# A change to a kernel

A Trainium2 kernel in raw Bass. Each change is traced through the code before it is run; then its result is given, and at the end why.

## The inputs

From the reference program:

~~~python
kernel_name = 'mk_gnn_ffn_d4_gnn_r32_e10b88'
~~~

The reference program's inputs, by name, type and shape:

~~~text
x: float32 [3125, 256]
src: int32 [53125]
dst: int32 [53125]
edge_attr_8: float32 [53125, 8]
edge_weight: float32 [53125]
L0_gnn_W: float32 [4, 256, 64]
L0_gnn_a_src: float32 [4, 64, 1]
L0_gnn_a_dst: float32 [4, 64, 1]
L0_ffn_router_w: float32 [8, 256]
L0_ffn_w1: float32 [8, 256, 256]
L0_ffn_b1: float32 [8, 256]
L0_ffn_w2: float32 [8, 256, 256]
L0_ffn_b2: float32 [8, 256]
L1_gnn_W_rel: float32 [256, 256]
L1_gnn_b_rel: float32 [256]
L1_gnn_W_root: float32 [256, 256]
L1_gnn_gamma: float32 [256]
L1_gnn_beta: float32 [256]
L1_ffn_W1: float32 [256, 1024]
L1_ffn_b1: float32 [1024]
L1_ffn_Wg: float32 [1024, 8]
L1_ffn_bg: float32 [8]
L1_ffn_Wd: float32 [8, 1024, 256]
L1_ffn_bd: float32 [8, 256]
L2_gnn_W1: float32 [256, 256]
L2_gnn_as1: float32 [256]
L2_gnn_ad1: float32 [256]
L2_gnn_b1: float32 [256]
L2_gnn_W2: float32 [256, 256]
L2_gnn_as2: float32 [256]
L2_gnn_ad2: float32 [256]
L2_gnn_b2: float32 [256]
L2_gnn_W3: float32 [256, 256]
L2_gnn_as3: float32 [256]
L2_gnn_ad3: float32 [256]
L2_gnn_b3: float32 [256]
L2_ffn_Wr: float32 [256, 8]
L2_ffn_br: float32 [8]
L2_ffn_ln_g: float32 [8, 256]
L2_ffn_ln_b: float32 [8, 256]
L2_ffn_W1: float32 [8, 256, 1024]
L2_ffn_b1: float32 [8, 1024]
L2_ffn_W2: float32 [8, 1024, 256]
L2_ffn_b2: float32 [8, 256]
L3_gnn_c1_w1: float32 [256, 256]
L3_gnn_c1_b1: float32 [256]
L3_gnn_c1_w2: float32 [256, 256]
L3_gnn_c1_b2: float32 [256]
L3_gnn_c1_g: float32 [256]
L3_gnn_c1_b: float32 [256]
L3_gnn_bn1_g: float32 [256]
L3_gnn_bn1_b: float32 [256]
L3_gnn_c2_w1: float32 [256, 256]
L3_gnn_c2_b1: float32 [256]
L3_gnn_c2_w2: float32 [256, 256]
L3_gnn_c2_b2: float32 [256]
L3_gnn_c2_g: float32 [256]
L3_gnn_c2_b: float32 [256]
L3_gnn_bn2_g: float32 [256]
L3_gnn_bn2_b: float32 [256]
L3_ffn_Wr: float32 [256, 8]
L3_ffn_br: float32 [8]
L3_ffn_W1: float32 [8, 256, 512]
L3_ffn_b1: float32 [8, 512]
L3_ffn_W2: float32 [8, 512, 256]
L3_ffn_b2: float32 [8, 256]
L3_ffn_gamma: float32 [256]
L3_ffn_beta: float32 [256]
~~~

## The kernel

This version passes the check below. Parts that the changes do not touch are left out, as marked.

~~~python
from contextlib import ExitStack
import concourse.bass as bass
from concourse import mybir
F32 = mybir.dt.float32
BF16 = mybir.dt.bfloat16
I32 = mybir.dt.int32
I16 = mybir.dt.int16
U16 = mybir.dt.uint16
ALU = mybir.AluOpType
ACT = mybir.ActivationFunctionType
AX_X = mybir.AxisListType.X
RMAX = bass.bass_isa.ReduceOp.max
PE, DVE, ACTIVATION = mybir.EngineType.PE, mybir.EngineType.DVE, mybir.EngineType.Activation
N, E, C = 3125, 53125, 256
P = 125
T = N // P
CH = E // P
KH = C // 128
GT = 5
# ... lines 20 to 27 stand in the diff
FIRSTS = 512
R_CH = CH // T
# ... lines 30 to 36 stand in the diff
SPANS = tuple((a, min(a + SPAN, N)) for a in range(0, N, SPAN))
LOOPED = 625
NX = 8
HEADS = 4
HO = C // HEADS
LN_EPS = 1e-5
class Phase:
    count = 0
    def __init__(self, nc):
# ... lines 46 to 58 left out
    def sb(self, name, shape, dt=F32):
        return self.stack.enter_context(self.nc.sbuf_tensor(self.tag + name, shape, dt))
    def psum(self, name, shape, dt=F32):
        return self.stack.enter_context(self.nc.psum_tensor(self.tag + name, shape, dt))
    def sem(self, name):
        self.sems.append(self.nc.alloc_semaphore(self.tag + name))
        return self.sems[-1]
# ... lines 66 to 71 left out
    def sb(self, name, shape, dt=F32):
        return self.stack.enter_context(self.nc.sbuf_tensor(self.name + "_" + name, shape, dt))
# ... lines 74 to 79 left out
class Steps:
    def __init__(self, eng, sem, base=0):
        self.eng, self.sem, self.base, self.n = eng, sem, base, 0
    def __call__(self, ins):
        self.n += 1
        ins.then_inc(self.sem, 1)
        self.eng.wait_ge(self.sem, self.base + self.n)
def tile(t):
    return bass.ds(t, 1)
# ... lines 89 to 92 left out
class Graph:
    def __init__(self, nc, stack):
        def sb(name, shape, dt=F32):
            return stack.enter_context(nc.sbuf_tensor(name, shape, dt))
        self.src = sb("src_col", [128, CH + PAD], I32)
        self.dst = sb("dst_col", [P, CH + PAD], I32)
        self.dstf = sb("dst_value", [P, CH + PAD])
        self.weight = sb("edge_weight_col", [P, CH + PAD])
        self.iota = sb("node_number", [P, N + WIN], I16)
        self.ident = sb("identity", [128, 128])
# ... lines 103 to 107 left out
    def blocks_of(self, nc, engine, j):
        _, values = nc.values_load_multi_w_load_instructions(self.blocks[0:1, tile(j), :].rearrange("p j k -> p (j k)"), engines=(engine,))
        before = nc.s_assert_within(values[TB], 0, CH * BLOCKS)
        found = []
        for s in range(TB):
            both = nc.s_assert_within(values[s], FIRSTS, FIRSTS * FIRSTS - 1)
            found.append((both % FIRSTS, both // FIRSTS, before))
            before = before + both // FIRSTS
        return found
    def tiles_of(self, nc, engine, r, n=1):
        _, values = nc.values_load_multi_w_load_instructions(self.tiles[0:1, bass.ds(r, n), :].rearrange("p r k -> p (r k)"), engines=(engine,))
# ... lines 119 to 121 left out
    def windows_of(self, eng, r):
        most = -(-N // WIN)
        first = eng.value_load(self.windows[0:1, 0, tile(r)], min_val=0, max_val=N - 1)
        count = eng.value_load(self.windows[0:1, 1, tile(r)], min_val=1, max_val=most)
        before = eng.value_load(self.windows[0:1, 2, tile(r)], min_val=0, max_val=most * ROUNDS)
        return first, count, before
def window_at(nc, first, w):
    at = nc.s_assert_within(first + w * WIN, 0, N - 1, skip_runtime_bounds_check_because="a round's last window starts at or before its last destination")
    return bass.ds(at, WIN)
def tile_at(nc, first, q):
    return nc.s_assert_within(first + q, 0, T - 1, skip_runtime_bounds_check_because="the tiles of a group end at its last tile")
def visit_after(nc, r, q, first, count, first_next):
    passed = (q + 1) // count
    at = (first + q + 1) * (1 - passed) + first_next * passed
    return (nc.s_assert_within(r + passed, 0, ROUNDS, skip_runtime_bounds_check_because="the visits of a group end with it"),
            nc.s_assert_within(at, 0, T - 1, skip_runtime_bounds_check_because="the tiles of a group end at its last tile"))
def turn_of(nc, v, n=2):
    return bass.ds(nc.s_assert_within(v % n, 0, n - 1, skip_runtime_bounds_check_because="a remainder by the number of turns"), 1)
def chunk_at(nc, c, n=1):
    return bass.ds(nc.s_assert_within(c, 0, CH + PAD - n, skip_runtime_bounds_check_because="the rounds of a block start at or before its last chunk"), n)
def load_graph(nc, g, src, dst, weight, x, X):
    with Phase(nc) as ph:
# ... lines 144 to 163 stand in the diff
        made = ph.sem("made")
        counted = ph.sem("counted")
        step = ph.sem("step")
        ends_ready = ph.sem("ends_ready")
        joined = ph.sem("joined")
        reached = ph.sem("reached")
        reach_turned = ph.sem("reach_turned")
        block = ph.block()
        @block.sync
        def _(sp):
            sp.wait_ge(cleared, 4)
            sp.dma_start(g.dst[:, 0:CH], dst).then_inc(loaded, 16)
            sp.dma_start(g.src[0:P, 0:CH], src).then_inc(loaded, 16)
            sp.dma_start(g.weight[:, 0:CH], weight).then_inc(loaded, 16)
            sp.dma_start(X[:], rows(x)).then_inc(x_loaded, 16)
            sp.wait_ge(x_loaded, 16)
        @block.gpsimd
        def _(pool):
            pool.memset(g.ident[:], 0.0).then_inc(made, 1)
            pool.wait_ge(made, 1)
            pool.affine_select(out=g.ident[:], in_=g.ident[:], compare_op=ALU.not_equal, fill=1.0, base=0,
# ... lines 185 to 191 stand in the diff
        @block.tensor
        def _(pe):
# ... lines 194 to 200 stand in the diff
        def _(dve):
            then = Steps(dve, step)
            dve.memset(g.src[:], 0).then_inc(cleared, 1)
            dve.memset(g.dst[:], 0).then_inc(cleared, 1)
            dve.memset(g.weight[:], 0.0).then_inc(cleared, 1)
            dve.memset(g.dstf[:], -1.0).then_inc(cleared, 1)
            then(dve.memset(g.zeros[:], 0.0))
            then(dve.memset(g.ones[:], 1.0))
            dve.wait_ge(cleared, 4)
            dve.wait_ge(loaded, 48)
            then(dve.tensor_copy(g.dstf[:, 0:CH], g.dst[:, 0:CH]))
            then(dve.tensor_copy(ends[:, 0], g.dstf[:, 0:CH]))
            then(dve.tensor_scalar(ends[:, 1], g.dstf[:, 0:CH], -1.0, float(N), ALU.mult, ALU.add))
            dve.sem_inc(ends_ready, 1)
            dve.wait_ge(counted, 3)
# ... lines 216 to 222 stand in the diff
                for h in range(2):
                    then(dve.tensor_tensor_reduce(out=scratch[:], in0=inside[:], in1=rank[:, h], scale=1.0,
# ... lines 225 to 231 stand in the diff
                then(dve.tensor_copy(q[:, 3, 1:n], q[:, 2, 0:n - 1]))
                a, b, s = 3, 4, 1
                while s < n:
                    then(dve.tensor_copy(q[:, b, 0:s], q[:, a, 0:s]))
                    then(dve.tensor_tensor(q[:, b, s:n], q[:, a, s:n], q[:, a, 0:n - s], ALU.add))
                    a, b, s = b, a, 2 * s
                then(dve.tensor_copy(total[:, 0:n], q[:, a, 0:n]))
            def divide_up(n, by, units, bits):
                then(dve.tensor_scalar(q[:, 1, 0:n], q[:, 1, 0:n], float(by - 1), float(by), ALU.add, ALU.max))
                then(dve.tensor_scalar(q[:, 1, 0:n], q[:, 1, 0:n], float((1 << bits) // by + 1), None, ALU.mult))
                then(dve.tensor_copy(qi[:, 0:n], q[:, 1, 0:n]))
# ... lines 243 to 252 stand in the diff
            then(dve.tensor_copy(g.blocks[:, :, TB:TB + 1], before[:].rearrange("p (j s) -> p j s", s=TB)[:, :, 0:1]))
            n = ROUNDS
            then(dve.tensor_reduce(round_ends[:], ends_all[0:1].rearrange("p h (r c) -> p h r c", r=n), AX_X, ALU.max))
            then(dve.tensor_tensor(q[:, 1, 0:n], round_ends[:, 0], round_ends[:, 1], ALU.add))
            then(dve.tensor_scalar(q[:, 1, 0:n], q[:, 1, 0:n], float(1 - N), None, ALU.add))
            then(dve.tensor_scalar(q[:, 0, 0:n], round_ends[:, 1], -1.0, float(N), ALU.mult, ALU.add))
            then(dve.tensor_copy(g.windows[0:1, 0, 0:n], q[:, 0, 0:n]))
            divide_up(n, WIN, g.windows[0:1, 1], bits=19)
            prefix(n, g.windows[0:1, 2])
            def tile_of(value, out):
                then(dve.tensor_scalar(q[:, 1, 0:n], value, 4195.0, None, ALU.mult))
# ... lines 264 to 269 left out
            then(dve.tensor_tensor(qi[:, 0:n], visits[:, 0:n], first[:, 0:n], ALU.subtract))
# ... lines 271 to 273 left out
            dve.wait_ge(counted, 4)
# ... lines 275 to 288 left out
    then(dve.scalar_tensor_tensor(out=var[:], in0=diff[:], scalar=0.25, in1=var[:], op0=ALU.mult, op1=ALU.add))
# ... lines 290 to 294 left out
def normalize(nc, g, X, XT, XN=None, unit_rows=False, twice=False, table=None, stored=None, ahead=()):
    with Phase(nc) as ph:
# ... lines 297 to 306 left out
        turned = ph.psum("turned", [128, GT, 512])
        stat = ph.sem("stat")
        step = ph.sem("step")
# ... lines 310 to 327 left out
        def _(dve):
# ... lines 329 to 335 left out
            if unit_rows:
                then(dve.tensor_tensor(b[:], rstd[:], rstd[:], ALU.mult))
                then(dve.tensor_tensor(b[:], b[:], var[:], ALU.mult))
                dve.tensor_scalar(b[:], b[:], float(C), None, ALU.mult).then_inc(var_ready, 1)
# ... lines 340 to 352 left out
            with dve.Fori(0, NG) as i:
                for k in range(GT):
# ... lines 355 to 358 left out
                    dve.tensor_scalar(slot[:, k], X[:, tile(t), :].rearrange("p a c -> p (a c)"), mean[:, tile(t)], rstd[:, tile(t)],
                                      ALU.subtract, ALU.mult).then_inc(slot_ready, 1)
        @block.scalar
        def _(act):
# ... lines 363 to 369 left out
            with act.Fori(0, NG) as i:
                for k in range(GT):
# ... lines 372 to 376 left out
                    act.activation(XT[:, :, nodes(i * GT + k)],
                                   turned[:, k, 0:KH * P].rearrange("p (h n) -> p h n", h=KH), ACT.Copy).then_inc(kept, 1)
# ... lines 379 to 401 left out
def project(nc, g, XT, weight, out, bias=None, relu=False, table=None, fold=(), att=None, loads=None, turn=1, last=True, ahead=()):
# ... lines 403 to 405 left out
    with Phase(nc) as ph:
# ... lines 407 to 411 left out
        acc = ph.psum("acc", [P, GT, 512])
# ... lines 413 to 420 left out
        stored = ph.sem("stored")
# ... lines 422 to 425 left out
        def _(sp):
# ... lines 427 to 434 left out
            if table:
# ... lines 436 to 440 left out
                sp.wait_ge(stored, 32 * NG * len(table))
        @block.vector
        def _(dve):
            dve.wait_ge(loaded, 16 * n_loads)
            then = Steps(dve, folded)
            at = width
# ... lines 447 to 453 left out
            def add(i, k):
                dve.wait_ge(multiplied, (i + 1) * GT + k + 1)
                dve.tensor_tensor(out[:, tile(i * GT + k), :].rearrange("p a c -> p (a c)"), acc[:, k, 0:width], b_all[:], ALU.add).then_inc(added, 1)
# ... lines 457 to 488 left out
        def _(act):
            act.sem_inc(kept, GT)
            if bias is None:
                with act.Fori(0, NG) as i:
                    for k in range(GT):
                        act.wait_ge(multiplied, (i + 1) * GT + k + 1)
                        act.activation(out[:, tile(i * GT + k), :].rearrange("p a c -> p (a c)"), acc[:, k, 0:full],
                                       ACT.Relu if relu else ACT.Copy).then_inc(kept, 1)
# ... lines 497 to 503 left out
class SumsLoads(Ahead):
    def __init__(self, nc, stack, name, weights):
        super().__init__(nc, stack, name)
        self.first = self.sb("first", [128, 2, T, GD])
        self.weights = weights
    def begin(self, sp):
        for n in range(2):
            sp.dma_start(self.first[:, n].rearrange("p h d -> p (h d)"), self.weights[n * ROWS:(n + 1) * ROWS, :]).then_inc(self.loaded, 16)
def aggregate(nc, g, weights, M, AT, loads, turn=1, last=True, ahead=()):
    with Phase(nc) as ph:
        heavy = (loads.first, ph.sb("second", [ROWS, 2, T, GD]))
        acc = ph.psum("acc", [128, 2, KH, 512])
# ... lines 516 to 526 left out
        def _(sp):
            def one(r, m):
                if m == 0:
                    sp.wait_ge(added, r * KH + KH)
                for n in range(2):
                    sp.dma_start(heavy[m][:, n].rearrange("p h d -> p (h d)"), weights[bass.ds((r * 2 + n) * ROWS, ROWS), :]).then_inc(loaded[m], 16)
# ... lines 533 to 541 left out
        def _(pe):
# ... lines 543 to 546 left out
            def one(r, i, m):
                pe.wait_ge(loaded[m], i * 32 + 32)
                for h in range(KH):
                    pe.wait_ge(kept, r * KH + h + 1)
                    for t in range(T):
                        last = pe.matmul(acc[:, m, h, 0:2 * GD], M[:, t, h * 128:(h + 1) * 128], heavy[m][0:P, :, t],
                                         start=(t == 0), stop=(t == T - 1))
                    last.then_inc(added, 1)
            over_pairs(pe, one)
        @block.scalar
        def _(act):
            def one(r, i, m):
                for h in range(KH):
# ... lines 560 to 567 stand in the diff
        scaled = ph.sb("scaled", [P, CH + PAD])
# ... lines 569 to 761 stand in the diff
def attend_edges(nc, g, table, a_dst, dst_flat, dst_row, X):
    W = C + HEADS
    GE = R_CH * P
    AW = PARTS_OF * HEADS
    NP = len(PIECES)
    with Phase(nc) as ph:
        own = ph.sb("own", [P, CH], I32)
        own16 = ph.sb("own16", [P, CH], I16)
        node_i = ph.sb("node_i", [P, T], I32)
        node = ph.sb("node", [P, T])
        far = ph.sb("far", [P, GE], BF16)
        rest = ph.sb("rest", [P, T, HEADS])
        a_part = ph.sb("a_part", [P, T, PARTS_OF, HEADS], BF16)
        zero16 = ph.sb("zero16", [P, R_CH * AW], BF16)
        index = ph.sb("index", [128, SETS, R_CH], I32)
# ... lines 777 to 787 left out
        total = ph.sb("total", [P, T, W])
        den = ph.sb("den", [P, T, HEADS])
        acc = ph.psum("acc", [P, 2, 512])
# ... lines 791 to 795 left out
        counted = ph.sem("counted")
        setup = ph.sem("setup")
        step = ph.sem("step")
# ... lines 799 to 808 left out
        turned = ph.sem("turned")
# ... lines 810 to 834 left out
        def _(pool):
            pool.iota(node_i[:], pattern=[[P, T]], base=0, channel_multiplier=1).then_inc(counted, 1)
            def rows_of(r, m, lo, n):
                for k in range(lo, lo + n):
                    pool.indirect_dma_start(message[:, m, k, :], None, table,
                                            bass.IndirectOffsetOnAxis(ap=index[:, m, k:k + 1], axis=0)).then_inc(landed[m], 16)
# ... lines 841 to 856 left out
        def _(sp):
            sp.dma_start(own[:], dst_flat).then_inc(own_loaded, 16)
# ... lines 859 to 861 left out
            def one(r, i, m):
                sp.wait_ge(ends_done, r + 1)
                sp.dma_start(dst_all[:, m], dst_row[bass.ds(r * GE, GE)].partition_broadcast(128)).then_inc(dst_loaded[m], 16)
# ... lines 865 to 867 left out
        def _(act):
            def indices(r, m):
                act.copy(index[:, m], g.src[:, bass.ds(r * R_CH, R_CH)]).then_inc(index_ready, 1)
            def ends(r, t, v):
                act.wait_ge(from_used, v + 1)
                act.activation(far[:], dst_all[0:P, turn_of(nc, r, SETS)].rearrange("p a e -> p (a e)"), ACT.Abs, bias=node[:, tile(t)]).then_inc(far_ready, 1)
# ... lines 874 to 898 left out
            act.wait_ge(setup, 2)
# ... lines 900 to 907 left out
        def _(dve):
# ... lines 909 to 917 left out
            dve.tensor_copy(own16[:], own[:]).then_inc(row_made, 1)
            dve.wait_ge(counted, 1)
# ... lines 920 to 922 left out
            for n in range(PARTS_OF):
                value = a_dst if n == 0 else rest
# ... lines 925 to 930 left out
            def spreads(r, t, v):
                for s, (lo, n) in enumerate(PIECES):
                    dve.wait_ge(spread_used, v * NP + s + 1)
                    dve.tensor_tensor(spread[:, lo:lo + n], g.iota[:, nodes(t)].unsqueeze(1).to_broadcast([P, n, P]),
                                      g.dstf[:, bass.ds(r * R_CH + lo, n)].unsqueeze(2).to_broadcast([P, n, P]),
                                      ALU.is_equal).then_inc(spread_ready, 1)
# ... lines 937 to 947 left out
            def scales(r, m):
                then = Steps(dve, step, r * STEPS + 3)
                dve.wait_ge(turned, r + 1)
# ... lines 951 to 956 left out
                for lo, n in PIECES:
                    rows_of = message[0:P, m, lo:lo + n]
                    o = rows_of[:, :, 0:C].rearrange("p k (h o) -> p k h o", h=HEADS)
                    dve.tensor_tensor(o, o, rows_of[:, :, C:W].unsqueeze(3).to_broadcast([P, n, HEADS, HO]), ALU.mult).then_inc(scaled, 1)
# ... lines 961 to 995 left out
        def _(pe):
            pe.wait_ge(setup, 5 + 2 * PARTS_OF)
            def terms(r, m, own_tiles):
                first, count, before = own_tiles
                at = term[:, m, 0:R_CH * AW]
# ... lines 1001 to 1016 left out
            def one(r, i, m, coming):
# ... lines 1018 to 1022 left out
                with pe.Fori(0, count) as q:
                    v = before + q
                    at = acc[:, turn_of(nc, v), 0:W].rearrange("p a c -> p (a c)")
# ... lines 1026 to 1051 left out
def route(nc, g, logits, picks, weight, guard=None):
    K = len(picks)
    with Phase(nc) as ph:
        order_i = ph.sb("order_i", [P, T, NX], I32)
        order = ph.sb("order", [P, T, NX])
        prob = ph.sb("prob", [P, T, NX])
        rest = ph.sb("rest", [P, T, NX])
        peak = ph.sb("peak", [P, T])
        key = ph.sb("key", [P, T])
        counted = ph.sem("counted")
        step = ph.sem("step")
# ... lines 1063 to 1098 left out
def place(nc, g, picks, owner, dest, plan):
    K = len(picks)
    KT = K * T
    MORE = N // UN
    UM = units_most(K)
    with Phase(nc) as ph:
        both = ph.sb("both", [P, T, NX])
# ... lines 1106 to 1109 left out
        edge = ph.sb("edge", [P, MORE])
# ... lines 1111 to 1119 left out
        lane_i = ph.sb("lane_i", [P, 1], I32)
        lane = ph.sb("lane", [P, 1])
# ... lines 1122 to 1127 left out
        value = ph.sb("value", [P, KT, 2, UM], BF16)
# ... lines 1129 to 1134 left out
        acc = ph.psum("acc", [P, 2, 512])
# ... lines 1136 to 1138 left out
        counted = ph.sem("counted")
        step = ph.sem("step")
# ... lines 1141 to 1147 left out
        def _(pool):
            pool.memset(earlier[:], 1.0).then_inc(made, 1)
            pool.wait_ge(made, 1)
            pool.affine_select(out=earlier[:], in_=earlier[:], compare_op=ALU.is_gt, fill=0.0, base=0,
                               pattern=[[1, P]], channel_multiplier=-1).then_inc(made, 1)
# ... lines 1153 to 1245 left out
def collect_rows(nc, made, weight, K, X, keep=None):
# ... lines 1247 to 1275 left out
def experts_on_units(nc, g, table, stored, made, owner, dest, plan, K, w1, b1, w2, b2, hidden, gain=None, offset=None):
    HC = hidden // 128
    UM = units_most(K)
    one_up = w1.shape[0] == 1
    with Phase(nc) as ph:
# ... lines 1281 to 1293 left out
        turned = ph.psum("turned", [128, 512])
# ... lines 1295 to 1298 left out
        cleared = ph.sem("cleared")
# ... lines 1300 to 1322 left out
        def _(pool):
            total = pool.value_load(plan[0:1, 2, 0:1], min_val=NX, max_val=UM)
# ... lines 1325 to 1460 left out
def sparse_experts(nc, g, logits, XN, X, table, stored, made, K, guard=None, keep=False, **weights):
    with ExitStack() as st:
        weight = st.enter_context(nc.sbuf_tensor(f"weight{Phase.count}", [P, T, K], F32))
        plan = st.enter_context(nc.sbuf_tensor(f"plan{Phase.count}", [P, 3, NX], I32))
# ... lines 1465 to 1471 left out
        collect_rows(nc, made, weight, K, X, keep=XN if keep else None)
def experts(nc, g, XT, share, out, loads, hidden):
    HC = hidden // 128
    with Phase(nc) as ph:
# ... lines 1476 to 1487 left out
        def _(pe):
            pe.wait_ge(loaded, 96)
            for e in range(2):
                with pe.Fori(0, NG) as i:
# ... lines 1492 to 1501 left out
                    for k in range(GT):
                        part = 0 if k < PARTS[1][0] else 1
# ... lines 1504 to 1547 left out
def dense_features(nc, g, inputs, out, loads, turn=1, last=True, ahead=()):
    M = len(inputs)
    with Phase(nc) as ph:
# ... lines 1551 to 1553 left out
        acc = ph.psum("acc", [128, 4, 512])
# ... lines 1555 to 1581 left out
def norm_over_nodes(nc, g, F, gamma, beta, relu, add=None):
    with Phase(nc) as ph:
# ... lines 1584 to 1593 left out
        step = ph.sem("step")
# ... lines 1595 to 1640 left out
def add_features(nc, g, F, X):
    with Phase(nc) as ph:
        slot = ph.sb("slot", [128, GT, KH, P])
        turned = ph.psum("turned", [P, GT, 512])
# ... lines 1645 to 1686 left out
def hidden_logits(nc, g, XT, loads, logits):
    hidden = loads.w1.shape[-1]
    HC = hidden // 128
    with Phase(nc) as ph:
# ... lines 1691 to 1701 left out
        turned = ph.sem("turned")
# ... lines 1703 to 1764 left out
def attend_nodes(nc, g, counts, XT, loads, turn, last, out):
    W = 6
    with Phase(nc) as ph:
# ... lines 1768 to 1787 left out
        low = ph.sb("low", [P, T])
        minus = ph.sb("minus", [P, 2])
        den = ph.sb("den", [P, 2])
        turned = ph.psum("turned", [P, 4, 512])
        acc = ph.psum("acc", [P, 2, 512])
# ... lines 1793 to 1803 left out
        low_ready = ph.sem("low_ready")
# ... lines 1805 to 1917 left out
            def keep(t, begin, end):
                for r in range(begin, end):
                    n = min(4, T - 4 * r)
                    act.wait_ge(run_used, t * RUNS + max(r - 3, 0))
                    act.wait_ge(run_turned, t * RUNS + r + 1)
                    act.activation(eT[:, r % 4, 0:n], turned[:, r % 4, 0:n * P].rearrange("p (a n) -> p a n", a=n),
                                   ACT.Copy).then_inc(run_kept, 1)
# ... lines 1925 to 1990 left out
        turned = ph.psum("turned", [128, GT, 512])
# ... lines 1992 to 2037 left out
        order_i = ph.sb("order_i", [1, 1, NX], I32)
        order = ph.sb("order", [1, 1, NX])
# ... lines 2040 to 2046 left out
        key = ph.sb("key", [1, 1])
# ... lines 2048 to 2050 left out
        acc = ph.psum("acc", [P, 512])
        loaded = ph.sem("loaded")
        counted = ph.sem("counted")
        step = ph.sem("step")
# ... lines 2055 to 2128 left out
        step = ph.sem("step")
# ... lines 2130 to 2157 left out
        step = ph.sem("step")
# ... lines 2159 to 2165 left out
        stored = ph.sem("stored")
# ... lines 2167 to 2259 left out
def build(nc, arrays, begin=0, end=8):
# ... lines 2261 to 2266 left out
    made = nc.dram_tensor("made", (wasted(2) + 2 * N, C), F32, kind="Internal").ap()
    counts = nc.dram_tensor("edge_counts", (GROUPS * GD, N), U16, kind="Internal").ap()
    weights = nc.dram_tensor("edge_sums", (GROUPS * ROWS, T * GD), F32, kind="Internal").ap()
    with ExitStack() as top:
# ... lines 2271 to 2274 left out
        if begin <= 0 < end:
            normalize(nc, g, X, XT)
            with ExitStack() as st:
                a_dst = st.enter_context(nc.sbuf_tensor("a_dst", [P, T, HEADS], F32))
# ... lines 2279 to 2382 left out
~~~

## The check

Each version is built for the chip and then run in the instruction-level simulator with its race detector on. The run must end, and the outputs must be finite and agree with the reference within bounds. A version can fail by a data race, a semaphore race, a deadlock, NaN or inf, wrong values, a read of memory that it has not written, or a refusal by the build. The simulator fills memory that was never written with NaN and refuses most reads of bytes that still belong to an earlier tile.

## Change 1, to the kernel above

~~~diff
--- before.py
+++ after.py
@@ -20,8 +20,8 @@
 NG = T // GT
 GN = GT * P
 PARTS = ((0, 3), (3, 2))
-BLK = 20
-TB = 5
+BLK = 10
+TB = 10
 GD = TB * BLK
 GROUPS = -(-N // GD)
 BLOCKS = GROUPS * TB
@@ -30,7 +30,9 @@
 ROUNDS = CH // R_CH
 WIN = 160
 assert ROUNDS * R_CH == CH
-LEAD = 3
+SETS_OF_BLOCKS = 4
+RING = 4
+EACH = BLOCKS // SETS_OF_BLOCKS
 PAD = R_CH + 1
 BIG = 1.0e30
 SPAN = 448
@@ -144,20 +146,21 @@
         node_i = ph.sb("node_i", [P, N + WIN], I32)
         rank_i = ph.sb("rank_i", [P, 2, CH], I32)
         rank = ph.sb("rank", [P, 2, CH])
-        start_i = ph.sb("start_i", [P, 2], I32)
-        start = ph.sb("start", [P, 2])
+        start_i = ph.sb("start_i", [P, SETS_OF_BLOCKS], I32)
+        start = ph.sb("start", [P, SETS_OF_BLOCKS])
         ends = ph.sb("ends", [P, 2, CH])
         ends_all = ph.sb("ends_all", [P, 2, CH])
         below = ph.sb("below", [P, CH])
         inside = ph.sb("inside", [P, CH])
         scratch = ph.sb("scratch", [P, CH])
-        reach = ph.sb("reach", [P, 2, 2])
-        both = ph.sb("both", [1, 2, 2, BLOCKS // 2])
+        reach = ph.sb("reach", [P, 2, SETS_OF_BLOCKS])
+        both = ph.sb("both", [1, 2, SETS_OF_BLOCKS, EACH])
         q = ph.sb("q", [1, 5, BLOCKS])
+        edge = ph.sb("edge", [1, 3, BLOCKS])
         qi = ph.sb("qi", [1, BLOCKS], I32)
         before = ph.sb("before", [1, BLOCKS], I32)
         round_ends = ph.sb("round_ends", [1, 2, ROUNDS])
-        turned = ph.psum("turned", [1, 2, 2, 256])
+        turned = ph.psum("turned", [1, 2, SETS_OF_BLOCKS, 128])
         cleared = ph.sem("cleared")
         loaded = ph.sem("loaded")
         x_loaded = ph.sem("x_loaded")
@@ -185,7 +188,7 @@
                                pattern=[[-1, 128]], channel_multiplier=1).then_inc(made, 1)
             pool.iota(rank_i[:, 0], pattern=[[1, CH]], base=1, channel_multiplier=0).then_inc(counted, 1)
             pool.iota(rank_i[:, 1], pattern=[[-1, CH]], base=CH, channel_multiplier=0).then_inc(counted, 1)
-            pool.iota(start_i[:], pattern=[[BLOCKS // 2 * BLK, 2]], base=0, channel_multiplier=BLK).then_inc(counted, 1)
+            pool.iota(start_i[:], pattern=[[EACH * BLK, SETS_OF_BLOCKS]], base=0, channel_multiplier=BLK).then_inc(counted, 1)
             pool.wait_ge(ends_ready, 1)
             pool.partition_all_reduce(ends_all[:], ends[:], P, RMAX).then_inc(joined, 1)
             pool.iota(node_i[:], pattern=[[1, N + WIN]], base=0, channel_multiplier=0).then_inc(counted, 1)
@@ -194,7 +197,7 @@
             pe.wait_ge(made, 2)
             pe.wait_ge(reached, 1)
             for h in range(2):
-                for m in range(2):
+                for m in range(SETS_OF_BLOCKS):
                     last = pe.transpose(turned[:, h, m, 0:P], reach[:, h, m:m + 1], g.ident[0:P, 0:P])
             last.then_inc(reach_turned, 1)
         @block.vector
@@ -216,7 +219,7 @@
             then(dve.tensor_copy(rank[:], rank_i[:]))
             then(dve.tensor_copy(start[:], start_i[:]))
             dve.wait_ge(joined, 1)
-            for m in range(2):
+            for m in range(SETS_OF_BLOCKS):
                 then(dve.tensor_scalar(below[:], ends_all[:, 0], start[:, m:m + 1], None, ALU.is_ge))
                 then(dve.tensor_scalar(inside[:], ends_all[:, 1], start[:, m:m + 1], float(N - BLK), ALU.add, ALU.is_gt))
                 then(dve.tensor_tensor(inside[:], inside[:], below[:], ALU.mult))
@@ -225,7 +228,7 @@
                                                   scalar=0.0, op0=ALU.mult, op1=ALU.max, accum_out=reach[:, h, m:m + 1]))
             dve.sem_inc(reached, 1)
             dve.wait_ge(reach_turned, 1)
-            then(dve.tensor_copy(both[:], turned[:, :, :, 0:BLOCKS // 2]))
+            then(dve.tensor_copy(both[:], turned[:, :, :, 0:EACH]))
             reached_by = both[:].rearrange("p h m n -> p h (m n)")
             def prefix(n, total):
                 then(dve.memset(q[:, 3], 0.0))
@@ -243,10 +246,16 @@
                 then(dve.tensor_scalar(units[:, 0:n], qi[:, 0:n], bits, None, ALU.arith_shift_right))
                 then(dve.tensor_copy(q[:, 2, 0:n], units[:, 0:n]))
             n = BLOCKS
+            first, end, again = (edge[:, k, 0:n] for k in range(3))
             then(dve.tensor_scalar(q[:, 0, 0:n], reached_by[:, 1, 0:n], -1.0, float(CH), ALU.mult, ALU.add))
             then(dve.tensor_tensor(q[:, 1, 0:n], reached_by[:, 0, 0:n], q[:, 0, 0:n], ALU.subtract))
-            then(dve.tensor_scalar(q[:, 2, 0:n], q[:, 1, 0:n], -float(LEAD), 1.0, ALU.add, ALU.max))
-            then(dve.tensor_scalar(q[:, 0, 0:n], q[:, 0, 0:n], float(CH - 1), None, ALU.min))
+            then(dve.tensor_scalar(q[:, 1, 0:n], q[:, 1, 0:n], 2.0, None, ALU.max))
+            then(dve.tensor_scalar(first, q[:, 0, 0:n], float(CH - 1), None, ALU.min))
+            then(dve.tensor_tensor(end, first, q[:, 1, 0:n], ALU.add))
+            then(dve.memset(again, 0.0))
+            then(dve.scalar_tensor_tensor(out=edge[:, 2, 1:n], in0=edge[:, 1, 0:n - 1], scalar=-1.0, in1=edge[:, 0, 1:n], op0=ALU.add, op1=ALU.is_equal))
+            then(dve.tensor_tensor(q[:, 2, 0:n], q[:, 1, 0:n], again, ALU.subtract))
+            then(dve.tensor_tensor(q[:, 0, 0:n], first, again, ALU.add))
             then(dve.scalar_tensor_tensor(out=q[:, 1, 0:n], in0=q[:, 2, 0:n], scalar=float(FIRSTS), in1=q[:, 0, 0:n], op0=ALU.mult, op1=ALU.add))
             then(dve.tensor_copy(g.blocks[:, :, 0:TB], q[:, 1, 0:n].rearrange("p (j s) -> p j s", s=TB)))
             prefix(n, before[:])
@@ -560,8 +569,12 @@
                     act.wait_ge(added, (r + 2) * KH + h + 1)
                     act.activation(AT[:, h, bass.ds(r * (2 * GD), 2 * GD)], acc[:, m, h, 0:2 * GD], ACT.Copy).then_inc(kept, 1)
             over_pairs(act, one)
+PARTS_OF = 3
 FLIPS = tuple((a, min(a + 4, T)) for a in range(0, T, 4))
 ROWS = 128
+CELLS = BLK * T
+KINDS = 1 + PARTS_OF
+BANKS = 4
 def count_edges(nc, g, counts, weights):
     with Phase(nc) as ph:
         srcf = ph.sb("srcf", [P, CH + PAD])
@@ -569,193 +582,199 @@
         hi_i = ph.sb("hi_i", [P, CH + PAD], I32)
         hi = ph.sb("hi", [P, CH + PAD])
         lo = ph.sb("lo", [P, CH + PAD])
-        key = ph.sb("key", [P, CH + PAD])
+        key = ph.sb("key", [P, 1 + CH + PAD])
         rest = ph.sb("rest", [P, CH + PAD])
-        part = ph.sb("part", [P, PARTS_OF, CH + PAD], BF16)
+        part = ph.sb("part", [P, KINDS, CH + PAD], BF16)
         base_i = ph.sb("base_i", [P, BLOCKS], I32)
         base = ph.sb("base", [P, BLOCKS])
-        ident16 = ph.sb("ident16", [P, P], BF16)
-        low = ph.sb("low", [P, 2, LEAD, P], BF16)
-        low_more = ph.sb("low_more", [P, 2, P], BF16)
-        heavy = ph.sb("heavy", [P, 2, PARTS_OF, LEAD, P], BF16)
-        heavy_more = ph.sb("heavy_more", [P, 2, PARTS_OF, P], BF16)
-        cell = ph.sb("cell", [P, 2, LEAD, BLK * T], BF16)
-        cell_more = ph.sb("cell_more", [P, 2, BLK * T], BF16)
-        turned = ph.sb("turned", [P, T, GD])
-        sums = ph.sb("sums", [ROWS, 2, T, GD])
-        total = ph.sb("total", [GD, N], U16)
-        acc = ph.psum("acc", [P, 2, 2, 512])
+        lane_i = ph.sb("lane_i", [P, ROWS], I32)
+        lane = ph.sb("lane", [P, ROWS], BF16)
+        order_i = ph.sb("order_i", [P, T, BLK], I32)
+        order = ph.sb("order", [P, CELLS], BF16)
+        ident16 = ph.sb("ident16", [P, ROWS], BF16)
+        zero16 = ph.sb("zero16", [P, ROWS], BF16)
+        ring = ph.sb("ring", [P, RING, KINDS, ROWS], BF16)
+        cell = ph.sb("cell", [P, RING, CELLS], BF16)
+        sums = ph.sb("sums", [ROWS, 2, 2, T, GD])
+        total = ph.sb("total", [GD, 2, N], U16)
+        acc = ph.psum("acc", [ROWS, BANKS, 512])
         flip = ph.psum("flip", [GD, 4, 512])
         based = ph.sem("based")
         setup = ph.sem("setup")
-        ready = ph.sem("ready")
-        low_ready = ph.sem("low_ready")
-        heavy_ready = ph.sem("heavy_ready")
-        more_ready = ph.sem("more_ready")
-        block_used = ph.sem("block_used")
-        more_used = ph.sem("more_used")
+        chunk_ready = ph.sem("chunk_ready")
+        cell_ready = ph.sem("cell_ready")
+        visit_used = ph.sem("visit_used")
+        block_summed = ph.sem("block_summed")
         block_kept = ph.sem("block_kept")
         flip_ready = ph.sem("flip_ready")
         flip_kept = ph.sem("flip_kept")
-        cleared = ph.sem("cleared")
-        stored = ph.sem("stored")
+        stored = [ph.sem(f"stored{m}") for m in range(2)]
         sums_stored = [ph.sem(f"sums_stored{m}") for m in range(2)]
         block = ph.block()
-        SETUP = 9 + 2 * PARTS_OF - 1
+        SETUP = 15 + 2 * PARTS_OF - 1
         @block.gpsimd
         def _(pool):
-            pool.iota(base_i[:], pattern=[[BLK * T, BLOCKS]], base=0, channel_multiplier=0).then_inc(based, 1)
+            pool.iota(base_i[:], pattern=[[CELLS, BLOCKS]], base=0, channel_multiplier=0).then_inc(based, 1)
+            pool.iota(lane_i[:], pattern=[[1, ROWS]], base=0, channel_multiplier=0).then_inc(based, 1)
+            pool.iota(order_i[:], pattern=[[1, T], [T, BLK]], base=0, channel_multiplier=0).then_inc(based, 1)
         @block.vector
         def _(dve):
             then = Steps(dve, setup)
-            dve.memset(sums[:], 0.0).then_inc(cleared, 1)
-            then(dve.tensor_copy(ident16[:], g.ident[0:P, 0:P]))
+            then(dve.memset(ident16[:], 0.0))
+            then(dve.tensor_copy(ident16[:, 0:P], g.ident[0:P, 0:P]))
+            then(dve.memset(zero16[:], 0.0))
+            then(dve.memset(ring[:], 0.0))
+            then(dve.memset(key[:], -1.0))
             then(dve.tensor_copy(srcf[:], g.src[0:P]))
             then(dve.tensor_scalar(scaled[:], srcf[:], 4195.0, None, ALU.mult))
             then(dve.tensor_copy(hi_i[:], scaled[:]))
             then(dve.tensor_scalar(hi_i[:], hi_i[:], 19, None, ALU.arith_shift_right))
             then(dve.tensor_copy(hi[:], hi_i[:]))
             then(dve.scalar_tensor_tensor(out=lo[:], in0=hi[:], scalar=-float(P), in1=srcf[:], op0=ALU.mult, op1=ALU.add))
-            then(dve.scalar_tensor_tensor(out=key[:], in0=g.dstf[:], scalar=float(T), in1=hi[:], op0=ALU.mult, op1=ALU.add))
+            then(dve.scalar_tensor_tensor(out=key[:, 1:1 + CH + PAD], in0=g.dstf[:], scalar=float(T), in1=hi[:], op0=ALU.mult, op1=ALU.add))
+            then(dve.memset(part[:, 0], 1.0))
             for n in range(PARTS_OF):
                 value = g.weight if n == 0 else rest
-                then(dve.tensor_copy(part[:, n], value[:]))
+                then(dve.tensor_copy(part[:, 1 + n], value[:]))
                 if n < PARTS_OF - 1:
-                    then(dve.tensor_tensor(rest[:], value[:], part[:, n], ALU.subtract))
-            dve.wait_ge(based, 1)
+                    then(dve.tensor_tensor(rest[:], value[:], part[:, 1 + n], ALU.subtract))
+            dve.wait_ge(based, 3)
             then(dve.tensor_copy(base[:], base_i[:]))
-            dve.sem_inc(block_used, 2)
-            dve.sem_inc(more_used, 2)
-            dve.sem_inc(block_kept, 2)
+            then(dve.tensor_copy(lane[:], lane_i[:]))
+            dve.tensor_copy(order[:], order_i[:].rearrange("p h d -> p (h d)")).then_inc(setup, 1)
+            dve.wait_ge(setup, SETUP + 1)
+            dve.sem_inc(visit_used, RING)
+            dve.sem_inc(block_kept, BANKS)
             dve.sem_inc(flip_kept, 4)
-            def cells(out, b, c):
-                dve.tensor_scalar(out, g.iota[:, 0:BLK * T], base[:, tile(b)], key[:, chunk_at(nc, c)], ALU.add, ALU.is_equal).then_inc(ready, 1)
+            def chunk(u, c):
+                dve.scalar_tensor_tensor(out=ring[:, turn_of(nc, u, RING)].rearrange("p a k n -> p (a k) n"),
+                                         in0=lane[:].unsqueeze(1).to_broadcast([P, KINDS, ROWS]), scalar=lo[:, chunk_at(nc, c)],
+                                         in1=part[:, :, chunk_at(nc, c)].to_broadcast([P, KINDS, ROWS]),
+                                         op0=ALU.is_equal, op1=ALU.mult).then_inc(chunk_ready, 1)
+            def cells(v, b, c):
+                dve.tensor_scalar(cell[:, turn_of(nc, v, RING)].rearrange("p a n -> p (a n)"), order[:], base[:, tile(b)],
+                                  key[:, chunk_at(nc, c)], ALU.add, ALU.is_equal).then_inc(cell_ready, 1)
             with dve.Fori(0, GROUPS) as j:
-                for s, (first, rounds, before) in enumerate(g.blocks_of(nc, DVE, j)):
+                for s, (first, new, before) in enumerate(g.blocks_of(nc, DVE, j)):
                     b = j * TB + s
-                    mine = turn_of(nc, b)
-                    dve.wait_ge(block_used, b + 1)
-                    dve.tensor_tensor(low[:, mine].rearrange("p a k n -> p (a k) n"), g.iota[:, 0:P].unsqueeze(1).to_broadcast([P, LEAD, P]),
-                                      lo[:, chunk_at(nc, first, LEAD)].unsqueeze(2).to_broadcast([P, LEAD, P]), ALU.is_equal).then_inc(low_ready, 1)
-                    for k in range(LEAD):
-                        cells(cell[:, mine, k].rearrange("p a n -> p (a n)"), b, first + k)
-                    dve.wait_ge(low_ready, before + b + 1)
-                    dve.tensor_tensor(heavy[:, mine].rearrange("p a n k m -> p (a n) k m"),
-                                      low[:, mine].rearrange("p a k m -> p a k m").to_broadcast([P, PARTS_OF, LEAD, P]),
-                                      part[:, :, chunk_at(nc, first, LEAD)].unsqueeze(3).to_broadcast([P, PARTS_OF, LEAD, P]), ALU.mult).then_inc(heavy_ready, 1)
-                    with dve.Fori(0, rounds) as i:
-                        more = turn_of(nc, before + i)
-                        dve.wait_ge(more_used, before + i + 1)
-                        dve.tensor_scalar(low_more[:, more].rearrange("p a n -> p (a n)"), g.iota[:, 0:P], lo[:, chunk_at(nc, first + i + LEAD)], None, ALU.is_equal).then_inc(low_ready, 1)
-                        cells(cell_more[:, more].rearrange("p a n -> p (a n)"), b, first + i + LEAD)
-                        dve.wait_ge(low_ready, before + b + i + 2)
-                        dve.tensor_tensor(heavy_more[:, more].rearrange("p a n m -> p (a n) m"), low_more[:, more].to_broadcast([P, PARTS_OF, P]),
-                                          part[:, :, chunk_at(nc, first + i + LEAD)].to_broadcast([P, PARTS_OF, P]), ALU.mult).then_inc(more_ready, 1)
+                    v = before + b
+                    dve.wait_ge(visit_used, v + 1)
+                    cells(v, b, first)
+                    with dve.Fori(0, new) as i:
+                        dve.wait_ge(visit_used, v + i + 2)
+                        chunk(before + i, first + i)
+                        cells(v + i + 1, b, first + i + 1)
         @block.tensor
         def _(pe):
-            pe.wait_ge(setup, SETUP)
-            def add(at, left, heavies, right, start=False, stop=False):
-                pe.matmul(at[:, 0, 0:BLK * T], left, right, start=start, stop=stop)
+            pe.wait_ge(setup, SETUP + 1)
+            def add(at, v, u, start):
+                right = cell[:, turn_of(nc, v, RING)].rearrange("p a n -> p (a n)")
+                left = ring[:, turn_of(nc, u, RING)].rearrange("p a k n -> p (a k) n")
+                pe.matmul(at[:, 0:CELLS], left[:, 0], right, start=start, stop=False, skip_group_check=True)
                 for n in range(PARTS_OF):
-                    last = pe.matmul(at[:, 1, 0:BLK * T], heavies[:, n], right, start=start and n == 0, stop=stop and n == PARTS_OF - 1)
-                return last
+                    last = pe.matmul(at[:, CELLS:2 * CELLS], left[:, 1 + n], right, start=False, stop=False, skip_group_check=True)
+                last.then_inc(visit_used, 1)
             def loops(at, block_of):
                 first = block_of * BLK
                 for t in sorted({first // P, (first + BLK - 1) // P}):
                     lo, hi = max(first, t * P), min(first + BLK, t * P + P, LOOPED)
                     if lo < hi:
-                        own = at[:, 0, 0:BLK * T].rearrange("p (d h) -> p d h", h=T)[:, lo - first:hi - first, t:t + 1].rearrange("p d h -> p (d h)")
-                        pe.matmul(own, ident16[:], ident16[:, lo - t * P:hi - t * P], start=False, stop=False)
+                        pe.matmul(at[:, t * BLK + lo - first:t * BLK + hi - first], ident16[:], ident16[:, lo - t * P:hi - t * P],
+                                  start=False, stop=False, skip_group_check=True)
             def products(j, s, own_blocks, block_of=None):
                 b = j * TB + s
-                _, rounds, before = own_blocks[s]
-                mine = turn_of(nc, b)
-                at = acc[:, mine].rearrange("p a s n -> p (a s) n")
-                left = low[:, mine].rearrange("p a k n -> p (a k) n")
-                heavies = heavy[:, mine].rearrange("p a n k m -> p (a n) k m")
-                right = cell[:, mine].rearrange("p a k n -> p (a k) n")
-                v = before + b * LEAD
+                _, new, before = own_blocks[s]
+                v = before + b
+                at = acc[:, s % BANKS if TB % BANKS == 0 else turn_of(nc, b, BANKS)].rearrange("p a n -> p (a n)")
                 pe.wait_ge(block_kept, b + 1)
-                pe.wait_ge(low_ready, before + b + 1)
-                pe.wait_ge(ready, v + LEAD)
-                pe.wait_ge(heavy_ready, b + 1)
-                add(at, left[:, 0], heavies[:, :, 0], right[:, 0], start=True)
+                pe.wait_ge(cell_ready, v + 1)
+                add(at, v, before + (RING - 1), True)
                 if block_of is not None:
                     loops(at, block_of)
-                for k in range(1, LEAD - 1):
-                    add(at, left[:, k], heavies[:, :, k], right[:, k])
-                with pe.Fori(0, rounds) as i:
-                    pe.wait_ge(low_ready, before + b + i + 2)
-                    pe.wait_ge(ready, v + i + (LEAD + 1))
-                    pe.wait_ge(more_ready, before + i + 1)
-                    more = turn_of(nc, before + i)
-                    add(at, low_more[:, more].rearrange("p a n -> p (a n)"), heavy_more[:, more].rearrange("p a n m -> p (a n) m"),
-                        cell_more[:, more].rearrange("p a n -> p (a n)")).then_inc(more_used, 1)
-                add(at, left[:, LEAD - 1], heavies[:, :, LEAD - 1], right[:, LEAD - 1], stop=True).then_inc(block_used, 1)
-            def turns(j):
-                pe.wait_ge(block_kept, (j + 1) * TB + 2)
-                for f, (a, e) in enumerate(FLIPS):
-                    pe.wait_ge(flip_kept, j * len(FLIPS) + f + 1)
-                    for h in range(a, e):
-                        last = pe.transpose(flip[:, f % 4, (h - a) * P:(h - a + 1) * P], turned[:, h], g.ident[0:P, 0:P])
-                    last.then_inc(flip_ready, 1)
-            def step(j, looped=None):
+                with pe.Fori(0, new) as i:
+                    pe.wait_ge(chunk_ready, before + i + 1)
+                    pe.wait_ge(cell_ready, v + i + 2)
+                    add(at, v + i + 1, before + i, False)
+                pe.matmul(at[:, 0:2 * CELLS], zero16[0:1, :], zero16[0:1, 0:1].to_broadcast([1, 2 * CELLS]), start=False, stop=True, skip_group_check=True).then_inc(block_summed, 1)
+            def turns(j, m, f):
+                a, e = FLIPS[f]
+                pe.wait_ge(block_kept, (j + 1) * TB + BANKS)
+                pe.wait_ge(flip_kept, j * len(FLIPS) + f + 1)
+                for h in range(a, e):
+                    last = pe.transpose(flip[:, f % 4, (h - a) * P:(h - a + 1) * P], sums[0:P, m, 0, h], g.ident[0:P, 0:P])
+                last.then_inc(flip_ready, 1)
+            def step(j, m, looped=None):
                 own_blocks = g.blocks_of(nc, PE, j + 1)
                 for s in range(TB):
                     products(j + 1, s, own_blocks, None if looped is None else looped * TB + s)
-                    if s == 0:
-                        turns(j)
+                    if s < len(FLIPS):
+                        turns(j, m, s)
             own_blocks = g.blocks_of(nc, PE, 0)
             for s in range(TB):
                 products(0, s, own_blocks, s)
             looped = -(-LOOPED // GD)
-            for j in range(looped - 1):
-                step(j, j + 1)
-            with pe.Fori(looped - 1, GROUPS - 1) as j:
-                step(j)
-            turns(GROUPS - 1)
+            ahead = looped - looped % 2
+            for j in range(ahead):
+                step(j, j % 2, j + 1 if j + 1 < looped else None)
+            with pe.Fori(ahead // 2, GROUPS // 2 - 1) as i:
+                step(i * 2, 0)
+                step(i * 2 + 1, 1)
+            step(GROUPS - 2, 0)
+            for f in range(len(FLIPS)):
+                turns(GROUPS - 1, 1, f)
         @block.scalar
         def _(act):
-            act.wait_ge(cleared, 1)
-            def keeps(j, i, m):
-                act.wait_ge(sums_stored[m], i * 16 + 16)
+            def keep(j, i, m, s):
+                b = j * TB + s
+                if s == 0:
+                    act.wait_ge(sums_stored[m], i * 16 + 16)
+                    if m == 0:
+                        act.wait_ge(flip_ready, i * (2 * len(FLIPS)))
+                act.wait_ge(block_summed, b + 1)
+                act.activation(sums[:, m, :, :, s * BLK:s * BLK + BLK],
+                               acc[:, turn_of(nc, b, BANKS), 0:2 * CELLS].rearrange("p a (k h d) -> p (a k) h d", k=2, h=T), ACT.Copy).then_inc(block_kept, 1)
+            def lay(j, i, m, f):
+                a, e = FLIPS[f]
+                if f == 0:
+                    act.wait_ge(stored[m], i * 16 + 16)
+                act.wait_ge(flip_ready, j * len(FLIPS) + f + 1)
+                act.activation(total[:, m, a * P:e * P], flip[:, f % 4, 0:(e - a) * P], ACT.Copy).then_inc(flip_kept, 1)
+            def step(j, i, m, i_next):
                 for s in range(TB):
-                    b = j * TB + s
-                    act.wait_ge(block_used, b + 3)
-                    for out, h in ((turned, 0), (sums[0:P, m], 1)):
-                        last = act.activation(out[:, :, s * BLK:s * BLK + BLK].rearrange("p h d -> p d h"),
-                                              acc[:, turn_of(nc, b), h, 0:BLK * T].rearrange("p a (d h) -> p (a d) h", h=T), ACT.Copy)
-                    last.then_inc(block_kept, 1)
-            def lays(j):
-                act.wait_ge(stored, j * 16 + 16)
-                for f, (a, e) in enumerate(FLIPS):
-                    act.wait_ge(flip_ready, j * len(FLIPS) + f + 1)
-                    act.activation(total[:, a * P:e * P], flip[:, f % 4, 0:(e - a) * P], ACT.Copy).then_inc(flip_kept, 1)
-            keeps(0, 0, 0)
+                    keep(j + 1, i_next, 1 - m, s)
+                    if s < len(FLIPS):
+                        lay(j, i, m, s)
+            for s in range(TB):
+                keep(0, 0, 0, s)
             with act.Fori(0, GROUPS // 2 - 1) as i:
-                lays(i * 2)
-                keeps(i * 2 + 1, i, 1)
-                lays(i * 2 + 1)
-                keeps(i * 2 + 2, i + 1, 0)
-            lays(GROUPS - 2)
-            keeps(GROUPS - 1, GROUPS // 2 - 1, 1)
-            lays(GROUPS - 1)
+                step(i * 2, i, 0, i)
+                step(i * 2 + 1, i, 1, i + 1)
+            step(GROUPS - 2, GROUPS // 2 - 1, 0, GROUPS // 2 - 1)
+            for f in range(len(FLIPS)):
+                lay(GROUPS - 1, GROUPS // 2 - 1, 1, f)
         @block.sync
         def _(sp):
-            sp.sem_inc(stored, 16)
             for m in range(2):
+                sp.sem_inc(stored[m], 16)
                 sp.sem_inc(sums_stored[m], 16)
-            with sp.Fori(0, GROUPS // 2) as i:
-                for m in range(2):
-                    j = i * 2 + m
-                    sp.wait_ge(block_kept, j * TB + (TB + 2))
-                    sp.dma_start(weights[bass.ds(j * ROWS, ROWS), :], sums[:, m].rearrange("p h d -> p (h d)")).then_inc(sums_stored[m], 16)
-                    sp.wait_ge(flip_kept, (j + 1) * len(FLIPS) + 4)
-                    sp.dma_start(counts[bass.ds(j * GD, GD), :], total[:]).then_inc(stored, 16)
+            def sums_of(j, m):
+                sp.wait_ge(block_kept, j * TB + (TB + BANKS))
+                sp.dma_start(weights[bass.ds(j * ROWS, ROWS), :], sums[:, m, 1].rearrange("p h d -> p (h d)")).then_inc(sums_stored[m], 16)
+            def counts_of(j, m):
+                sp.wait_ge(flip_kept, j * len(FLIPS) + (len(FLIPS) + 4))
+                sp.dma_start(counts[bass.ds(j * GD, GD), :], total[:, m]).then_inc(stored[m], 16)
+            sums_of(0, 0)
+            with sp.Fori(0, GROUPS // 2 - 1) as i:
+                counts_of(i * 2, 0)
+                sums_of(i * 2 + 1, 1)
+                counts_of(i * 2 + 1, 1)
+                sums_of(i * 2 + 2, 0)
+            counts_of(GROUPS - 2, 0)
+            sums_of(GROUPS - 1, 1)
+            counts_of(GROUPS - 1, 1)
             for m in range(2):
                 sp.wait_ge(sums_stored[m], 8 * GROUPS + 16)
-            sp.wait_ge(stored, 16 * GROUPS + 16)
-PARTS_OF = 3
+                sp.wait_ge(stored[m], 8 * GROUPS + 16)
 FROM = 3
 SETS = 3
 PIECES = ((0, 5), (5, 4), (9, 4), (13, 4))
~~~

### Trace

1. Hunks in order.
 - Constants: BLK 20→10, TB 5→10. GD stays 100, GROUPS 32, BLOCKS 160→320. LEAD goes; RING = 4 and EACH = 80 arrive.
 - `load_graph`: start, reach, both and `turned` are cut for four sets of 80 blocks; an `edge` buffer is new.
 - Block table: the first chunk and the count, both adjusted by an `again` flag, are packed per block.
 - `count_edges`: `low`/`heavy`/`_more` become `ring` and `cell` (four turns). `sums` holds counts and weights in two halves, and `total` gets two halves. PSUM is acc (4 banks) and flip (4 banks). Semaphores become chunk_ready, cell_ready, visit_used and block_summed, and `stored` is split in two.
 - ACT and SP loops are reordered: `keep` of group j+1 is interleaved with `lay` of group j.

2. Block table. `start_i` gives 800m + 10p, so sets of 80 blocks join up. `turned` [1,2,4,128] fp32 is 4096 B, two banks, with transposes 125 wide. The count is at least 2 and `again` takes at most 1, so the packed value is at least 512, which meets `s_assert_within(values[s], FIRSTS, ...)`. The stored first is at most 424 + 1 = 425, below 512. `edge[:, 2, 0]` is 0 by `dve.memset(again, 0.0)`. No fault.

3. Is the shared visit of a block right? Visit 0 uses `key` column `first`, which is chunk first−1 because key is shifted by one, with ring slot (before+3)%4, the last chunk made. With again = 1 that chunk is the block's true first chunk. With again = 0, chunk first−1 holds no edge of the block, so the cell is zero and the finite ring content multiplies it away. For block 0 the key column is −1 and the ring is cleared. This is consistent.

4. Ring and cell reuse. Visit V writes cell V%4 after `visit_used` reaches V+1; it starts at 4, so visit V−4 is done. Chunk u is written at visit V = u+b+1. With no block boundary chunk u−4 was used at V−4; with one, its shared visit is at V−4 or earlier. Both are covered by `dve.wait_ge(visit_used, v + i + 2)`.

5. Setup count. `then` runs for ident16 (2), zero16, ring, key, srcf, scaled, hi_i (2), hi, lo, key, part: 13. Three part copies and two rests make 18, base and lane 20 = SETUP. `order` makes 21, which PE awaits. Values in `order` reach 249 and in `lane` 127, both exact in bf16.

6. PSUM. acc takes 4 banks and flip 4: all eight. The counts' first matmul has start=True and clears the bank's bits; columns 250–499 then find clear bits and overwrite, as the Trainium skill's PSUM page describes for later groups in disjoint columns. The closing zero matmul adds 0 over 500 columns. Values are sound.

7. Flip slots. `f % 4` restarts each group, so f = 0 of group 1 reuses bank 0, last used by f = 4 of group 0, while the flip_kept wait of 8 only proves flips 0–3. `turns` also waits block_kept ≥ (j+1)·10 + 4, which includes `keep(j, 9)`; on ACT that comes after `lay(j−1, 6)`, and the skill calls ACT's queue strict FIFO. The race suspicion closes there.

8. `sums` reuse on ACT. Half 0 is rewritten by `keep(2i, ...)`, whose guards are `act.wait_ge(sums_stored[m], i * 16 + 16)` and, for m == 0, `act.wait_ge(flip_ready, i * (2 * len(FLIPS)))`. len(FLIPS) = 7. PE increments flip_ready once per `turns(j, m, f)`, hence 7 per group. Is 14i reachable at that place in ACT's order?

9. ACT by hand. First `keep(0, 0, 0, s)` for s = 0..9, with flip_ready ≥ 0. Fori i = 0 runs step(0, 0, 0, 0): `keep(1, 0, 1, s)`, m = 1, no flip wait, with `lay(0, 0, 0, s)` for s < 7. After it, block_kept = 4 + 20 = 24 and flip_kept = 4 + 7 = 11. Next step(1, 0, 1, 1): at s = 0 it calls `keep(2, 1, 0, 0)`, which waits sums_stored[0] ≥ 32 (the store of group 0, reachable) and flip_ready ≥ 14. `lay(1, 0, 1, 0)` stands after this keep.

10. PE by hand. Step j = 0 multiplies group 1 and does turns(0, 0..6): flip_ready = 7. Step j = 1 runs products(2, s), then turns(1, 1, s). Products for blocks b = 20..23 need block_kept ≥ 21..24, available. turns(1, f) for f = 0..3 need block_kept ≥ 24 and flip_kept ≥ 8..11, available. flip_ready becomes 7 + 4 = 11. Then products(2, 4), b = 24, waits `block_kept, b + 1` = 25. Only `keep(2, ..., 0)` can supply that.

11. Even past that wait, turns(1, 1, 4) needs flip_kept ≥ 7 + 4 + 1 = 12, which only `lay(1, 0, 1, 0)` supplies, behind the same keep. So ACT waits for flip_ready 14 while PE stops at 11, and PE waits for ACT. Could another engine raise either? flip_ready is incremented only in `turns`; block_kept and flip_kept are raised only by ACT after DVE's initial 4s. The cycle is closed: the wait asks for both groups 0 and 1, although half 0 is read only by group 0.

12. Remaining places. SP's `sums_of(0, 0)`, `counts_of(0, 0)` and `sums_of(1, 1)` get their waits: block_kept 14, flip_kept 11, block_kept 24. `counts_of(1, 1)` needs flip_kept 18 and stalls too. SBUF grows by roughly 11 KB in this phase; the whole total cannot be formed because the graph and phase remainder is omitted.

13. Weighing. Ring, cells, flip slots and accumulation close. The flip_ready wait of 14 at group 2 blocks on every schedule, whatever the data, early in `count_edges`. Nothing printed shows a refusal or race met before it. The forecast is a hang with ACT and PE waiting on each other.

Verdict before the run: it deadlocks (chance of passing: 4 in 100).

### Result

The version deadlocked.

~~~text
DeadlockException: Deadlock detected!
simulate(): machine quiescent with 5 timeline(s) still parked — deadlock:
  Core 0: PE waits for ACT, ACT waits for PE.
  The program has branches, so an instruction said to be still to come may never run.
  Core 0: PE is stuck at I-40193 (FusedRegOps, just before kernel.py:673): p5_block_kept (Sem106) is 24 and must be >= 25. ACT I-18862 (Activation, kernel.py:734) adds 1 on each pass of its loop, and ACT is stuck in that loop at I-41349; 29 more instructions would add to it.
  Core 0: ACT is stuck at I-41349 (FusedRegOps, just before kernel.py:734): p5_flip_ready (Sem107) is 11 and must be >= 14. PE I-9147 (Matmult, kernel.py:704) would add 1, but comes 31 instructions after I-40193, where PE is stuck; 58 more instructions would add to it.
  Core 0: SP is stuck at I-41366 (FusedRegOps, just before kernel.py:765): p5_flip_kept (Sem108) is 11 and must be >= 18. ACT I-18869 (Activation, kernel.py:741) adds 1 on each pass of its loop, and ACT is stuck in that loop at I-41349; 27 more instructions would add to it.
  Core 0: DVE is stuck at I-39787 (FusedRegOps, just before kernel.py:650): p5_visit_used (Sem104) is 61 and must be >= 62. PE I-9080 (Matmult, kernel.py:675) would add 1, but comes 9 instructions after I-40193, where PE is stuck; 151 more instructions would add to it.
  ... the rest is left out
~~~

## Trying a fix

Steps 9 to 11 found this cycle: `p5_flip_ready` at 11 of 14 is `keep(2, 1, 0, 0)`, and `p5_block_kept` at 24 of 25 is block 24. Half 0 needs only 14i - 7 = 7, which `lay(0, 0, 0, 6)` already awaited; half 1 is covered likewise.

~~~diff
--- before.py
+++ after.py
@@ -729,6 +729,4 @@
                 if s == 0:
                     act.wait_ge(sums_stored[m], i * 16 + 16)
-                    if m == 0:
-                        act.wait_ge(flip_ready, i * (2 * len(FLIPS)))
                 act.wait_ge(block_summed, b + 1)
                 act.activation(sums[:, m, :, :, s * BLK:s * BLK + BLK],
~~~

Before `keep(j + 1, ...)` rewrites a half, ACT has passed `lay(j - 1, ..., 6)`, whose wait for 7j transposes covers every read of that half's old counts. The order therefore stays, and the wait for group j's transposes goes. SP's stores and both flip and accumulator turns close by hand over all 32 groups. No buffer or count changes. The remaining risk is a value fault in later phases that the hang hid. Chance of passing: 86 in 100.

The patched version passed the check.

The patched version passed, which confirms that the removed wait closed the cycle and that no later fault was hidden behind it in the simulator; it was not run on a chip. The patch cures the fault and gives up no overlap. The forecast's "7j transposes" is wrong: `lay(j - 1, ..., 6)` waits for 7j increments of `flip_ready`, and each follows all the transposes of one `FLIPS` entry, four in most.

## Why change 1 failed

The rule, from the code: a wait must not need increments that come after work it blocks. Before the change, `lays(i * 2)` stood ahead of `keeps(i * 2 + 1, i, 1)` on ACT, so its `flip_ready` waits already kept `turned` from being rewritten early. A chip would hang too, since the cycle lies in the engines' own instruction order.

The trace in hindsight. Steps 8 to 11 decided it, and they hold. The message prints the stops of ACT and PE; the 12 that the fifth flip of group 1 asks of `flip_kept` comes from the code alone. The failing run settles nothing about the later groups. That the ring, cell and flip reuse of steps 4 and 7 is sound is supported by the run of the patched version, which keeps those lines. The SBUF total of step 12 rested on omitted lines, but both versions built. No second fault showed.

To carry over. When loops of two engines are interleaved group by group, run the first groups by hand and compare each added wait's target with the count the other engine can reach before it needs the waiter. Check also whether an earlier wait on the same in-order engine already covers the buffer.
